# A change to a kernel

A Trainium2 kernel in raw Bass. Each change is traced through the code before it is run; then its result is given, and at the end why.

## The inputs

The reference program's inputs, by name, type and shape:

~~~text
x: float32 [2, 512, 128]
ctx_512: float32 [2, 77, 64]
L0_attn_Wqkv_w: float32 [128, 128]
L0_attn_Wqkv_b: float32 [128]
L0_attn_U: float32 [8, 32]
L0_attn_Wo_w: float32 [128, 128]
L0_xattn_Wq: float32 [128, 128]
L0_xattn_Wkv: float32 [256, 64]
L0_xattn_Wo: float32 [128, 128]
L0_ffn_w1: float32 [8, 352, 128]
L0_ffn_w2: float32 [8, 128, 352]
L0_ffn_w3: float32 [8, 352, 128]
L0_ffn_new_w1: float32 [1, 352, 128]
L0_ffn_new_w2: float32 [1, 128, 352]
L0_ffn_new_w3: float32 [1, 352, 128]
L0_ffn_gate_weight: float32 [8, 128]
L0_ffn_new_gate_weight: float32 [1, 128]
L0_ffn_gate_bias: float32 [1]
L1_attn_W_dt: float32 [128, 128]
L1_attn_b_dt: float32 [128]
L1_attn_W_B: float32 [16, 128]
L1_attn_W_C: float32 [16, 128]
L1_attn_D_param: float32 [128]
L1_attn_A_log: float32 [128, 16]
L1_attn_gamma: float32 [128]
L1_attn_beta: float32 [128]
L1_xattn_Wq: float32 [128, 128]
L1_xattn_bq: float32 [128]
L1_xattn_Wk: float32 [64, 128]
L1_xattn_bk: float32 [128]
L1_xattn_Wv: float32 [64, 128]
L1_xattn_bv: float32 [128]
L1_xattn_Wo: float32 [128, 128]
L1_xattn_bo: float32 [128]
L1_ffn_g1: float32 [128]
L1_ffn_g2: float32 [128]
L1_ffn_wq: float32 [128, 1024]
L1_ffn_wk: float32 [128, 256]
L1_ffn_wv: float32 [128, 256]
L1_ffn_wo: float32 [1024, 128]
L1_ffn_router_w: float32 [128, 8]
L1_ffn_router_b: float32 [8]
L1_ffn_w1: float32 [8, 128, 256]
L1_ffn_w2: float32 [8, 128, 256]
L1_ffn_w3: float32 [8, 256, 128]
L2_attn_WQ: float32 [128, 128]
L2_attn_bQ: float32 [128]
L2_attn_WK: float32 [128, 128]
L2_attn_bK: float32 [128]
L2_attn_WV: float32 [128, 128]
L2_attn_bV: float32 [128]
L2_attn_WO: float32 [128, 128]
L2_attn_bO: float32 [128]
L2_attn_WQr: float32 [8, 16]
L2_attn_WKr: float32 [8, 16]
L2_xattn_Wq: float32 [128, 1024]
L2_xattn_Wk: float32 [64, 1024]
L2_xattn_Wv: float32 [64, 1024]
L2_xattn_Wo: float32 [1024, 128]
L2_xattn_bo: float32 [128]
L2_ffn_router_weight: float32 [32, 128]
L2_ffn_router_bias: float32 [32]
L2_ffn_gate_w: float32 [32, 64, 128]
L2_ffn_up_w: float32 [32, 64, 128]
L2_ffn_down_w: float32 [32, 128, 64]
L2_ffn_shared_gate_w: float32 [128, 128]
L2_ffn_shared_up_w: float32 [128, 128]
L2_ffn_shared_down_w: float32 [128, 128]
L3_attn_proj: float32 [16, 8, 32]
L3_attn_w_qkv: float32 [384, 128]
L3_attn_w_out: float32 [128, 128]
L3_attn_b_out: float32 [128]
L3_attn_gamma: float32 [128]
L3_attn_beta: float32 [128]
L3_attn_w1: float32 [512, 128]
L3_attn_b1: float32 [512]
L3_attn_w2: float32 [128, 512]
L3_attn_b2: float32 [128]
L3_xattn_ln1_g: float32 [128]
L3_xattn_ln1_b: float32 [128]
L3_xattn_ln2_g: float32 [128]
L3_xattn_ln2_b: float32 [128]
L3_xattn_a1_wq: float32 [16, 128, 32]
L3_xattn_a1_wk: float32 [16, 128, 32]
L3_xattn_a1_wv: float32 [16, 128, 32]
L3_xattn_a1_li1_w: float32 [512, 128]
L3_xattn_a1_li1_b: float32 [128]
L3_xattn_a1_lnx_g: float32 [128]
L3_xattn_a1_lnx_b: float32 [128]
L3_xattn_a1_lny_g: float32 [128]
L3_xattn_a1_lny_b: float32 [128]
L3_xattn_a1_ln3_g: float32 [128]
L3_xattn_a1_ln3_b: float32 [128]
L3_xattn_a1_li2_w: float32 [128, 512]
L3_xattn_a1_li2_b: float32 [512]
L3_xattn_a1_li3_w: float32 [512, 128]
L3_xattn_a1_li3_b: float32 [128]
L3_xattn_a2_wq: float32 [16, 128, 32]
L3_xattn_a2_wk: float32 [16, 64, 32]
L3_xattn_a2_wv: float32 [16, 64, 32]
L3_xattn_a2_li1_w: float32 [512, 128]
L3_xattn_a2_li1_b: float32 [128]
L3_xattn_a2_lnx_g: float32 [128]
L3_xattn_a2_lnx_b: float32 [128]
L3_xattn_a2_lny_g: float32 [64]
L3_xattn_a2_lny_b: float32 [64]
L3_xattn_a2_ln3_g: float32 [128]
L3_xattn_a2_ln3_b: float32 [128]
L3_xattn_a2_li2_w: float32 [128, 512]
L3_xattn_a2_li2_b: float32 [512]
L3_xattn_a2_li3_w: float32 [512, 128]
L3_xattn_a2_li3_b: float32 [128]
L3_ffn_W_r: float32 [128, 128]
L3_ffn_W_k: float32 [128, 128]
L3_ffn_W_v: float32 [128, 128]
L3_ffn_mu_r: float32 [128]
L3_ffn_mu_k: float32 [128]
~~~

## The kernel

This version passes the check below. Parts that the changes do not touch are left out, as marked.

~~~python
# ... lines 1 to 3 stand in the diff
from concourse import mybir
from concourse.alu_op_type import AluOpType as ALU
ACT = mybir.ActivationFunctionType
F32 = mybir.dt.float32
BF16 = mybir.dt.bfloat16
U32 = mybir.dt.uint32
AX_X = mybir.AxisListType.X
P = 128
B, S = 2, 512
TOK = B * S
NT = TOK // P
ST = S // P
HEADS = 16
SK = 77
CTX = 64
# ... lines 19 to 22 left out
        self.sem, self.base, self.sent = sem, 0, 0
    def up(self, n=1):
        self.sent += n
        return self.sem
    def at(self, n):
        return self.base + n
def width(pack):
    return sum(cols for _, _, cols in MATRICES[pack])
class Core:
    def __init__(self, nc, ctx):
        self.nc, self.ctx, self.counters = nc, ctx, {}
    def sb(self, name, shape, dt=F32):
        return self.ctx.enter_context(self.nc.sbuf_tensor(name, shape, dt))
    def ps(self, name, shape, dt=F32):
        return self.ctx.enter_context(self.nc.psum_tensor(name, shape, dt))
    def big1(self, a, n):
        return self.big[0][:, a:a + n]
    def big2(self, a, n):
        return self.big[1][:, a:a + n]
    def big3(self, a, n):
        return self.big[2][:, a:a + n]
    def m(self, name):
        return self.matrices[name]
# ... lines 46 to 49 left out
        at = 0
# ... lines 51 to 56 left out
        memory, at = self.memories[pack]
# ... lines 58 to 67 left out
            def _(sp):
                for pack in packs:
                    sp.wait_ge(self.loaded[pack], 16)
def counter(c, name):
    if name not in c.counters:
        c.counters[name] = Signal(c.ctx.enter_context(c.nc.semaphore(name)))
    s = c.counters[name]
    s.base = s.sent
    return s
def seq(eng, step, ins):
    ins.then_inc(step.up(), 1)
    eng.wait_ge(step.sem, step.sent)
# ... lines 80 to 121 left out
def matmul_stream(c, units, load=None):
    nc = c.nc
    product_ready, act_freed, dve_freed = counter(c, "product_ready"), counter(c, "act_freed"), counter(c, "dve_freed")
    dve_step = counter(c, "dve_step")
    freed = []
    count = {"act": 0, "dve": 0}
# ... lines 128 to 146 left out
        def _(act):
            for u, unit in enumerate(units):
                if unit[3] == "act":
                    act.wait_ge(product_ready.sem, product_ready.at(u + 1))
                    unit[4](act, bank(u)).then_inc(act_freed.up(), 1)
        @block.vector
        def _(dve):
            for u, unit in enumerate(units):
                if unit[3] == "dve":
                    dve.wait_ge(product_ready.sem, product_ready.at(u + 1))
                    unit[4](dve, bank(u), dve_step).then_inc(dve_freed.up(), 1)
def act_copy(c, dst, bias=None, scale=1.0, func=None):
# ... lines 159 to 161 left out
        return c.nc.scalar.activation(dst, bank, func or ACT.Identity, bias=0.0 if bias is None else bias, scale=scale)
    return emit
def dve_copy(c, dst, bias=None, row=None):
# ... lines 165 to 171 left out
def halves(c, products, rows, dst, bias=None, first="act"):
    other = "dve" if first == "act" else "act"
    out = []
    for half, who in ((0, first), (1, other)):
# ... lines 176 to 186 left out
    dve_step = counter(c, "dve_step")
# ... lines 188 to 268 left out
def turn(c, src, ntiles, cols, dst):
    nc = c.nc
    turned_ready, act_freed, dve_freed = counter(c, "turned_ready"), counter(c, "act_freed"), counter(c, "dve_freed")
    units = [(k, t) for k in range(cols // P) for t in range(0, ntiles, 4)]
    with nc.Block() as block:
# ... lines 274 to 283 left out
        def _(act):
            for u, (k, t) in enumerate(units):
                if u % 2 == 0:
                    act.wait_ge(turned_ready.sem, turned_ready.at(u + 1))
                    nc.scalar.copy(dst[:, k, t * P:(t + 4) * P], c.bank[u % 8][:, :]).then_inc(act_freed.up(), 1)
        @block.vector
        def _(dve):
            for u, (k, t) in enumerate(units):
                if u % 2:
                    dve.wait_ge(turned_ready.sem, turned_ready.at(u + 1))
                    nc.vector.tensor_copy(dst[:, k, t * P:(t + 4) * P], c.bank[u % 8][:, :]).then_inc(dve_freed.up(), 1)
def attention(c, key_tiles, dk, operands, vop, scale, Y, mask=None, load=None, loaded=None, stacks=None):
    nc = c.nc
    G = 2 if dk == 64 else 4
    turned = dk == 8
    HB = 2 if dk == 64 else 4
    W = P // HB
    M = dk + 1 if turned else dk
    nkt, klen = len(key_tiles), sum(key_tiles)
    groups = [(b, h) for b in range(B) for h in range(0, HEADS, G)]
    rounds = [(g, jb, i) for g in range(len(groups)) for jb in range(G // HB) for i in range(nkt)]
    per_group = G // HB * nkt
    pairs = HB // 2
    nbanks = len(rounds) // nkt
    packed = ST * klen <= S
    units = [(j, tl) for tl in ([list(range(ST))] if packed else [[t] for t in range(ST)]) for j in range(G)]
    U = len(units)
    per_round = U // per_group
    NU = U * len(groups)
    NEP = 4
    SA = c.banks[:, 0:2, :]
    SC = [c.banks[:, 2:4, :], c.banks[:, 4:6, :]]
    OV, DEN = c.bank[6], c.bank[7]
    folded = stacks.folded if stacks else True
    NB = c.banks.rearrange("p i t -> p (i t)")[:, 0:S * 2].bitcast(BF16).rearrange("p (j t) -> p j t", t=S)
    (raw_ready, max_ready, negmax_ready, negmax_turned, negmax_moved, score_ready, exp_ready, value_ready,
     out_moved, out_turned, out_normed, masked_ready, cleared, dve_step) = (counter(c, n) for n in (
         "raw_ready", "max_ready", "negmax_ready", "negmax_turned", "negmax_moved", "score_ready", "exp_ready",
         "value_ready", "out_moved", "out_turned", "out_normed", "masked_ready", "cleared", "dve_step"))
    ones_ready = counter(c, "ones_ready")
    E, EM, OT, MX, RC = c.E, c.EM, c.OT, c.MX[:, 0:G], c.RC
    NM = c.NM.rearrange("p z t (j r) -> p z t j r", j=4)[:, :, :, 0:G]
    if stacks:
        operands = stacks.operands
    def start(i):
        return i * P if mask == "causal" else 0
    def last_key(t):
        return (t + 1) * P if mask == "causal" else klen
    def raw_scores(pe, n):
        g, (j, tl) = n // U, units[n % U]
        if n >= 2:
            pe.wait_ge(max_ready.sem, max_ready.at(n - 1))
        if n >= U and n % U == 0:
            pe.wait_ge(negmax_moved.sem, negmax_moved.at(n // U))
        if loaded and n % (NU // B) == 0:
            pe.wait_ge(loaded[n // (NU // B)].sem, loaded[n // (NU // B)].sent)
        if stacks and n == 0 and stacks.resident:
            pe.wait_ge(*stacks.keys_loaded())
        if stacks and n % U == 0:
            pe.wait_ge(*stacks.first_loaded(g))
# ... lines 344 to 353 left out
    def turn_negmax(pe, g):
        pe.wait_ge(negmax_ready.sem, negmax_ready.at(g + 1))
        for t in range(ST):
            to = slice(t * P, (t + 1) * P)
# ... lines 358 to 363 left out
    def scores(pe, r, between):
        g, jb, i = rounds[r]
        b, ks, n0 = groups[g][0], key_tiles[i], start(i)
        heads = [(jb * HB + x, groups[g][1] + jb * HB + x) for x in range(HB)]
        if r % per_group == 0:
            pe.wait_ge(negmax_moved.sem, negmax_moved.at(g + 1))
            if stacks:
                pe.wait_ge(*stacks.second_loaded(g))
        dst = []
        for x in range(HB):
            pair = r * pairs + x // 2
            if x % 2 == 0 and pair >= 2:
                pe.wait_ge(exp_ready.sem, exp_ready.at(pair - 1))
            dst.append(SC[pair % 2][0:ks, x % 2, n0:S])
        for x, (j, h) in enumerate(heads):
# ... lines 379 to 382 left out
            if folded and x % 2:
                last.then_inc(score_ready.up(), 1)
# ... lines 385 to 388 left out
        for x, (j, h) in enumerate(heads):
            last = nc.tensor.matmul(dst[x], c.pick[:, j, 0:ks], c.NMT[:, g % 2, n0:S], start=False, stop=(mask != "causal"))
            if mask != "causal" and x % 2:
                last.then_inc(score_ready.up(), 1)
        if mask == "causal":
            for x in range(HB):
                last = nc.tensor.matmul(dst[x], c.ident_bf[:], c.before_key[:, 0:S - n0], start=False, stop=True)
                if x % 2:
                    last.then_inc(score_ready.up(), 1)
    def values(pe, r):
        g, jb, i = rounds[r]
        b, ks, n0, n = groups[g][0], key_tiles[i], start(i), r // nkt
# ... lines 401 to 407 left out
        first, end = i == 0, i == nkt - 1
# ... lines 409 to 437 left out
        j, tl = units[n % U]
# ... lines 439 to 449 left out
        hi, lo = NM[:, g % 2, :, :, 0], NM[:, g % 2, :, :, 1]
        seq(dve, dve_step, nc.vector.tensor_scalar(hi, m, -1.0, None, ALU.mult))
        last = nc.vector.scalar_tensor_tensor(out=lo, in0=m, scalar=-1.0, in1=hi, op0=ALU.mult, op1=ALU.subtract)
# ... lines 453 to 456 left out
        tr = DEN[:, :].rearrange("p (t j w) -> p t j w", t=ST, j=HB)
        seq(dve, dve_step, nc.vector.reciprocal(RC[:, n % 2], tr[:, :, :, dk]))
        dst = Y[:, b * ST:(b + 1) * ST, h * dk:(h + HB) * dk].rearrange("p t (j d) -> p t j d", j=HB)
        nc.vector.tensor_tensor(dst, tr[:, :, :, 0:dk], RC[:, n % 2].unsqueeze(3).broadcast_to([P, ST, HB, dk]),
                                ALU.mult).then_inc(out_normed.up(), 1)
    def place(n):
        g, jb, _ = rounds[n * nkt]
        return Y[:, (groups[g][1] + jb * HB) // HB, groups[g][0] * S:(groups[g][0] + 1) * S]
# ... lines 465 to 470 left out
        at = (r - nkt - 1) % nkt * part
        last = nc.vector.reciprocal(OT[:, n % 2, at:at + part], OT[:, n % 2, at:at + part])
# ... lines 473 to 486 left out
    def ended(r):
        return r // nkt if 0 <= r < len(rounds) and r % nkt == nkt - 1 else None
    def move_negmax(dve, g):
        dve.wait_ge(negmax_turned.sem, negmax_turned.at(g + 1))
        if folded:
            nc.vector.tensor_copy(negmax_rows(g), NB[96:98]).then_inc(negmax_moved.up(), 1)
        else:
            nc.vector.tensor_copy(c.NMT[:, g % 2, :], NB[:, 0, :]).then_inc(negmax_moved.up(), 1)
# ... lines 495 to 497 left out
    def ahead(r):
        first = (r + per_group + 1) * per_round
        return list(range(first, min(first + per_round, NU)))
    def next_group(r):
        return r // per_group + 1 if r % per_group == per_group - 1 and r + 1 < R else None
    R = len(rounds)
# ... lines 504 to 506 left out
        later = c.key_later[:].unsqueeze(1).broadcast_to([P, 2, P])
        for pair in range(R * pairs):
# ... lines 509 to 514 left out
    with nc.Block() as block:
        if load:
            block.sync(load)
        if stacks:
            @block.sync
            def _(sp):
# ... lines 521 to 527 left out
                for g in range(2, len(groups)):
                    sp.wait_ge(score_ready.sem, score_ready.at((g - 1) * per_group * pairs))
# ... lines 530 to 541 left out
        def _(pe):
# ... lines 543 to 549 left out
            for r in range(R + 3):
                soon = ahead(r)
                split = per_round // 4 if folded and pairs == 2 and next_group(r) is None else 0
# ... lines 553 to 567 left out
        def _(act):
            for r in range(R + 3):
# ... lines 570 to 573 left out
                ks, n0 = key_tiles[rounds[r][2]], start(rounds[r][2])
                for m in range(pairs):
                    pair = r * pairs + m
                    act.wait_ge(score_ready.sem, score_ready.at(pair + 1))
                    if pair >= NEP:
                        act.wait_ge(value_ready.sem, value_ready.at((pair - NEP) // pairs + 1))
                    nc.scalar.activation(E[pair % NEP][0:ks, :, n0:S], SC[pair % 2][0:ks, :, n0:S], ACT.Exp,
                                         scale=scale).then_inc(exp_ready.up(), 1)
        @block.vector
        def _(dve):
            if turned:
                nc.vector.memset(OV[:, :], 0.0).then_inc(cleared.up(), 1)
# ... lines 586 to 591 left out
            for r in range(R + 3 + nkt):
                if next_group(r) is not None:
                    negmax(dve, next_group(r))
                    move_negmax(dve, next_group(r))
                if not turned and (nkt == 1 or dk == 64):
                    norm_in_place(dve, r)
                for n in ahead(r):
                    reduce_max(dve, n)
                if not turned and nkt > 1 and dk != 64:
# ... lines 601 to 606 stand in the diff
        self.c, self.dk, self.keys, self.resident, self.kv = c, dk, keys, resident, kv
        self.folded = not resident
        self.G = P // dk
        self.per = 3 if dk == 32 else 2
        self.stacks = [tuple(range(a, a + self.per)) for a in range(0, 6, self.per)]
        n = self.leads = len(self.stacks) - 1
        self.first = [counter(c, f"first_stacks_{z}") for z in range(3)]
        self.second = [counter(c, f"last_stack_{z}") for z in range(2)]
        self.all_keys = counter(c, "all_keys")
        view = lambda a, k, heads: a.bitcast(BF16).rearrange("p (k j t) -> p k j t", k=k, j=heads)
        if resident:
            size = resident * B * keys // 2
# ... lines 619 to 625 left out
    def load(self, sp, slot, dram, parts, size, stacks, loaded, b, h):
        for k, products in enumerate(stacks):
            for s, product in enumerate(products):
                src = dram[:, parts[product], h // self.G, b * size:(b + 1) * size].rearrange("(j d) t -> d j t", d=self.dk)
                sp.dma_start(slot[s * self.dk:(s + 1) * self.dk, k, :, 0:size], src).then_inc(loaded.up(16), 16)
    def load_first(self, sp, g, group):
        z, stacks = g % 3, self.stacks[:-1]
# ... lines 633 to 635 left out
    def load_second(self, sp, g, group):
        z, stacks = g % 2, self.stacks[-1:]
# ... lines 638 to 640 left out
    def load_keys(self, sp):
        n = B * self.keys
        for k, products in enumerate(self.stacks):
            dst = self.k_stacks[0][:, k] if k < self.leads else self.k_stacks[1][:, 0]
            for s, product in enumerate(products):
                for x in range(self.G):
                    src = self.c.k_wide[:, K_PARTS[product], 0:self.resident // self.G, 0:n].rearrange("(x d) k t -> x d k t", x=self.G)[x]
                    sp.dma_start(dst[s * self.dk:(s + 1) * self.dk].rearrange("p (k x) t -> p x k t", x=self.G)[:, x], src).then_inc(
                        self.all_keys.up(16), 16)
    def keys_loaded(self):
        return self.all_keys.sem, self.all_keys.at(16 * 6 * self.G)
# ... lines 652 to 677 left out
        counter(c, n) for n in ("product_ready", "high_ready", "rest_ready", "mid_ready", "low_ready"))
    rest = [spans[0][:, z * S:(z + 1) * S] for z in range(3)]
    spans, at, parts = [spans[0][:, 3 * S:]] + spans[1:], 0, []
    for _, _, n, _ in units:
# ... lines 682 to 687 left out
        def _(pe):
            for u, (lhsT, rhs, n, _) in enumerate(units):
                if u >= 8:
                    pe.wait_ge(rest_ready.sem, rest_ready.at(u - 7))
                nc.tensor.matmul(c.bank[u % 8][:, 0:n], lhsT, rhs, start=True, stop=True).then_inc(product_ready.up(), 1)
# ... lines 693 to 712 left out
        def _(pool):
            for u, (_, _, n, _) in enumerate(units):
                pool.wait_ge(mid_ready.sem, mid_ready.at(u + 1))
                nc.gpsimd.tensor_tensor(parts[u][:, 2, 0:n], rest[u % 3][:, 0:n], parts[u][:, 1, 0:n],
                                        ALU.subtract).then_inc(low_ready.up(), 1)
        @block.sync
        def _(sp):
            for u, (_, _, n, dst) in enumerate(units):
                sp.wait_ge(low_ready.sem, low_ready.at(u + 1))
                sp.dma_start(dst, parts[u][:, :, 0:n]).then_inc(c.stored_parts, 16)
                c.nparts += 16
def split_heads(c, qT, kT, n):
    nc = c.nc
    parts_ready, zeros_ready, dve_step = (counter(c, name) for name in ("parts_ready", "zeros_ready", "dve_step"))
# ... lines 727 to 746 left out
        stacks = lambda dram, a, m: dram[:, :, a:a + m].rearrange("(h x d) s t -> x (d s) h t", x=2, d=8)
# ... lines 748 to 755 left out
        def _(dve):
            for b in range(B):
                split(dve, qT[:, b * S:(b + 1) * S], c.q_parts[:, :, b * S:(b + 1) * S], c.rest_q[:, b * S:(b + 1) * S])
                if kT is not None:
                    split(dve, kT[:, b * n:(b + 1) * n], c.k_parts[:, :, b * n:(b + 1) * n], c.rest_k[:, b * n:(b + 1) * n])
        @block.gpsimd
        def _(pool):
            for b in range(B):
                nc.gpsimd.memset(zeroed[:, :, b * S // 2:(b + 1) * S // 2], 0.0).then_inc(zeros_ready.up(), 1)
        @block.scalar
        def _(act):
            keys = c.KH[96:98] if kT is None or n == S else c.KH[96:98].rearrange("p (h t) -> p h t", t=TOK)[:, :, 0:B * n]
            ones = c.ones[96:98, 0:1] if len(keys.shape) == 2 else c.ones[96:98, 0:1].unsqueeze(2)
            nc.scalar.copy(keys, ones.broadcast_to(list(keys.shape)))
# ... lines 770 to 785 left out
    place = lambda u: c.KH[0:96, u * S:(u + 1) * S]
    turned = lambda u: c.banks_bf[u % 8][0:96, :]
# ... lines 788 to 815 left out
        def _(act):
            for u in range(0, B * HEADS // 2, 2):
                act.wait_ge(turned_ready.sem, turned_ready.at(u + 1))
                nc.scalar.copy(place(u), turned(u)).then_inc(act_freed.up(), 1)
# ... lines 820 to 874 left out
        def _(act):
            for half in range(2):
                act.wait_ge(turned_ready.sem, turned_ready.at(half + 1))
                nc.scalar.copy(qT_bf[:, half * S:(half + 1) * S], c.bank_bf[:, 0:S]).then_inc(act_freed.up(), 1)
# ... lines 879 to 883 left out
        def _(pe):
            for t in range(NT):
                nc.tensor.matmul(c.bank[t][:, 0:P], qT_bf[:, t * P:(t + 1) * P], signT,
                                 start=True, stop=True).then_inc(product_ready.up(), 1)
# ... lines 888 to 896 left out
def attention_8(c, key_tiles, dst, scale, load, chunked=False):
    single = len(key_tiles) == 1
    def operands(b, h, folded=False):
        R = 98 if folded else 96
# ... lines 901 to 913 left out
    attention(c, key_tiles, 8, operands, vop, scale, dst, load=load, loaded=c.heads_loaded)
# ... lines 915 to 919 left out
        def _(pe):
            nc.tensor.matmul(c.bank[0][:, 0:P], aT, bT, start=True, stop=True).then_inc(product_ready.up(), 1)
        @block.vector
        def _(dve):
            dve.wait_ge(product_ready.sem, product_ready.at(1))
            nc.vector.tensor_tensor(dst, c.bank[0][:, 0:P], c.m("same_head"), ALU.mult)
# ... lines 926 to 976 left out
        values = c.VH[:, 0:B * HEADS * 36].rearrange("p (t bl i e) -> p t bl i e", t=NT, bl=4, i=4)
        @block.gpsimd
        def _(pool):
            seq(pool, pool_step, nc.gpsimd.memset(values[:, :, :, :, 8], 1.0))
            cut_values(lambda dst, src: seq(pool, pool_step, nc.gpsimd.tensor_copy(dst, src)), (0, 1))
        @block.scalar
        def _(act):
            cut_values(nc.scalar.copy, (2, 3))
    keys = c.big1(2 * TOK, TOK).rearrange("p (t bl i d) -> p t bl i d", t=NT, bl=4, i=4)
    with nc.Block() as block:
        @block.vector
        def _(dve):
            for bl in range(4):
                for cl in range(4):
                    src = c.total[32 * bl:32 * bl + 32].rearrange("p t (i cl d) -> p t i cl d", i=4, cl=4)[:, :, :, cl, :]
                    nc.vector.tensor_copy(keys[32 * cl:32 * cl + 32, :, bl], src)
# ... lines 993 to 1003 left out
        def _(dve):
            nc.vector.tensor_tensor(c.total[:], c.X[:], c.Y8, ALU.add)
    add_and_norm(c, total=c.total, out=c.X, turned=[(c.XT, None, None)])
def cross_kv(c, wk, wv, bk=None, bv=None):
# ... lines 1008 to 1011 left out
    units = [([(wk, ctxT)], P, B * SK, "act", act_copy(c, c.ckT[:], bias=bk))]
# ... lines 1013 to 1023 left out
        def _(pool):
            c.nc.gpsimd.memset(ap, value)
def cross_attention_8(c, wq, wk, wv, wo, bq, bk, bv, bo):
    units, one = cross_kv(c, wk, wv, bk, bv)
# ... lines 1028 to 1034 left out
def moe(c, srcT, parts, cwT_parts, mix, outT, load=None):
    nc = c.nc
    gate_ready, gated, hidden_ready, hidden_used, acc_ready, dve_step, act_mid = (counter(c, n) for n in (
        "gate_ready", "gated", "hidden_ready", "hidden_used", "acc_ready", "dve_step", "act_mid"))
    n = len(parts)
    steps = [(half, k) for half in range(2) for k in range(n)]
    G, U, CW, ACC = c.bank[0:2], c.bank[2:4], c.bank[4:6], c.bank[6]
# ... lines 1042 to 1114 left out
        def _(pe):
            for t in range(NT):
                nc.tensor.matmul(c.bank[0][:, t * 32:t * 32 + E], srcT[:, t * P:(t + 1) * P], w, start=True, stop=True)
# ... lines 1118 to 1141 left out
        def _(act):
            for half in range(2):
                act.wait_ge(cw_turned.sem, cw_turned.at(half + 1))
                nc.scalar.copy(c.cwT[:, half * S:(half + 1) * S], c.bank_bf[0:96, 0:S]).then_inc(act_freed.up(), 1)
# ... lines 1146 to 1148 left out
        last = nc.vector.max(c.top_v[:, t, :], values[:, t, 0:E])
    seq(dve, step, last)
    for t in range(NT):
        last = nc.vector.max_index(c.top_i[:, t, :], c.top_v[:, t, :], values[:, t, 0:E])
# ... lines 1153 to 1159 left out
    E = L0E
# ... lines 1161 to 1179 left out
        def _(act):
            act.wait_ge(biased.sem, biased.at(1))
            nc.scalar.activation(sc, sel, ACT.Sigmoid).then_inc(scored.up(), 1)
# ... lines 1183 to 1192 left out
def layer1_scan(c):
    nc = c.nc
    N = 16
    xnT, dtT, uT = c.big1(0, TOK), c.big1(TOK, TOK), c.big1(2 * TOK, TOK)
    ex, mx = c.big1(3 * TOK, TOK), c.big1(4 * TOK, TOK)
    weights = c.big1(5 * TOK, 96).rearrange("p (k n) -> p k n", k=3)
    bc, mid = (c.big1(6 * TOK + i * S, S)[0:96].bitcast(BF16) for i in range(2))
    rest = c.big1(7 * TOK, TOK)[0:96]
    pick = c.big3(0, N * P)[0:96].bitcast(BF16).rearrange("p (n m) -> p n m", n=2 * N)
# ... lines 1202 to 1230 left out
        def _(pe):
            pe.wait_ge(weights_ready.sem, weights_ready.at(1))
            for z in range(2):
                last = nc.tensor.matmul(c.bank[z][0:96, :], weights.rearrange("p k n -> p (k n)"), xnT[:, z * S:(z + 1) * S], start=True, stop=True)
            last.then_inc(bc_ready.up(), 1)
# ... lines 1236 to 1243 left out
        def _(pool):
            nc.gpsimd.tensor_copy(weights[:, :, 0:N], c.m("L1_WBT").unsqueeze(1).broadcast_to([P, 3, N]))
            nc.gpsimd.tensor_copy(weights[:, :, N:2 * N], c.m("L1_WCT").unsqueeze(1).broadcast_to([P, 3, N])).then_inc(weights_ready.up(), 1)
            nc.gpsimd.tensor_copy(pick[:, 0:N // 2, :], c.pick_id[:, 0:N // 2].unsqueeze(2).broadcast_to([96, N // 2, P]))
# ... lines 1248 to 1269 left out
        def _(act):
            for s, (n, z) in enumerate(steps):
                if s >= 2:
                    act.wait_ge(decay_used.sem, decay_used.at(s - 1))
                nc.scalar.activation(a[:, s % 2, :], dtT[:, z * S:(z + 1) * S], ACT.Exp, scale=c.negA[:, n:n + 1]).then_inc(a_ready.up(), 1)
# ... lines 1275 to 1296 left out
def heads_natural(c, srcT, w, cols, V, width, tiles=NT):
    units = []
# ... lines 1299 to 1313 left out
    V = c.VH[:, 0:NT * 4 * 64].rearrange("p (t h e) -> p t h e", t=NT, h=4)
# ... lines 1315 to 1322 left out
    size = 3 * S // 2
# ... lines 1324 to 1383 left out
    E = L1E
# ... lines 1385 to 1430 left out
        def _(act):
            act.wait_ge(top_done.sem, top_done.at(1))
            nc.scalar.activation(s_(7), s_(7), ACT.Exp).then_inc(weights_done.up(), 1)
# ... lines 1434 to 1453 left out
        def _(pe):
            for half in range(2):
                for kk in range(4):
                    last = nc.tensor.transpose(c.bank[half][:, kk * P:(kk + 1) * P], hT[:, (half * 4 + kk) * P:(half * 4 + kk + 1) * P], c.ident[:])
                last.then_inc(own_ready.up(), 1)
# ... lines 1459 to 1471 left out
    V = c.VH[:, 0:NT * HEADS * 9].rearrange("p (t h e) -> p t h e", t=NT, h=HEADS)
# ... lines 1473 to 1475 left out
    units = halves(c, lambda half: [(c.m("L2_WQ"), x(half))], P, qf, bias=c.col("L2_attn_bQ"))
# ... lines 1477 to 1489 left out
    V = c.VH[0:SK, 0:B * HEADS * 64].rearrange("p (b h e) -> p b h e", b=B, h=HEADS)
    ctxT = c.m("ctxT")[0:CTX]
    split = []
    for kk in range(8):
        cols = slice(kk * P, (kk + 1) * P)
        split.append((c.m("L2x_Wk")[0:CTX, cols], ctxT, B * SK, c.k_wide[:, :, kk, 0:B * SK]))
    for kk in range(8):
        cols = slice(kk * P, (kk + 1) * P)
# ... lines 1498 to 1500 left out
    units = []
# ... lines 1502 to 1508 left out
def layer2_moe(c):
    nc, step = c.nc, counter(c, "dve_step")
    E, NG, PG = L2E, 4, 8
# ... lines 1512 to 1520 left out
        def _(act):
            lg = c.bank[0][:, 0:NT * 32].rearrange("p (t e) -> p t e", t=NT)
            nc.scalar.activation(sc, lg, ACT.Sigmoid).then_inc(scored.up(), 1)
# ... lines 1524 to 1555 left out
    pick = c.pick_expert.rearrange("p e m -> p (e m)")
# ... lines 1557 to 1568 left out
        def _(dve):
            c.nc.vector.tensor_copy(c.pick_expert, c.pick_id[:, 0:n].unsqueeze(2).broadcast_to([96, n, width]))
def feed_forward(c, srcT, w1, b1, w2, b2, base, total, **norm):
    h = c.big1(4 * TOK, 4 * TOK).rearrange("p (k t) -> p k t", k=4)
    units = []
    for k in range(4):
        for half in range(2):
# ... lines 1576 to 1580 left out
def layer3_attention(c):
# ... lines 1582 to 1586 left out
    V = c.VH[:, 0:NT * 4 * 33].rearrange("p (t h e) -> p t h e", t=NT, h=4)
# ... lines 1588 to 1591 left out
    units = halves(c, lambda half: [(w[:, 0:P], c.XT[:, half * S:(half + 1) * S])], P, qT)
# ... lines 1593 to 1598 left out
    with nc.Block() as block:
# ... lines 1600 to 1623 left out
        def _(act):
            for s in range(len(jobs)):
                act.wait_ge(low_ready.sem, low_ready.at(s + 1))
                nc.scalar.activation(tmp[:, s % 4, :], tmp[:, s % 4, :], ACT.Exp).then_inc(e_ready.up(), 1)
    def kv_emit(j, b):
        def emit(dve, bank, step):
            mask = c.m("block_kv")
# ... lines 1631 to 1636 left out
    Y = c.Y8f.rearrange("p (t j h d) -> p t j h d", t=NT, j=4, h=4)
# ... lines 1638 to 1640 left out
        def _(pe):
            for t in range(NT):
                for j in range(4):
                    last = nc.tensor.matmul(c.bank[t % 8][:, j * 36:(j + 1) * 36], qf[:, j, t * P:(t + 1) * P], kv[:, j, t // ST, :], start=True, stop=True)
                last.then_inc(attn_ready.up(), 1)
# ... lines 1646 to 1655 left out
    rows = (c.row("L3_attn_gamma"), c.row("L3_attn_beta"))
# ... lines 1657 to 1662 left out
        def _(dve):
            nc.vector.tensor_tensor(c.X[:], c.X[:], c.XN[:], ALU.add)
    add_and_norm(c, out=c.X, turned=[(c.XT, None, None)])
def layer3_xattn(c):
# ... lines 1667 to 1669 left out
    y = c.big2(0, 4 * TOK).rearrange("p (k t) -> p k t", k=4)
    xn, yn, x3T = c.big3(4 * TOK, TOK), c.big3(5 * TOK, TOK), c.big3(6 * TOK, TOK)
    for a in (1, 2):
        A = f"{L}a{a}_"
        src = c.X if a == 1 else c.total
        add_and_norm(c, base=src, total=src, out=x, rows=(c.row(f"{L}ln{a}_g"), c.row(f"{L}ln{a}_b")))
        turned = [(xn, c.col(A + "lnx_g"), c.col(A + "lnx_b"))]
        if a == 1:
            turned.append((yn, c.col(A + "lny_g"), c.col(A + "lny_b")))
# ... lines 1679 to 1697 stand in the diff
        else:
            V = c.VH[0:SK, 0:B * HEADS * 32].rearrange("p (t h e) -> p t h e", t=B, h=HEADS)
            for b in range(B):
# ... lines 1701 to 1709 stand in the diff
        with nc.Block() as block:
            @block.vector
            def _(dve):
                step = counter(c, "dve_step")
                seq(dve, step, nc.vector.tensor_tensor(c.total[:], c.total[:], x[:], ALU.add))
                if a == 2:
                    nc.vector.tensor_tensor(c.total[:], c.total[:], c.X[:], ALU.add)
    add_and_norm(c, base=c.total, total=c.total, out=c.X, turned=[(c.XT, None, None)])
def context_norm(c, A):
# ... lines 1719 to 1725 left out
    with nc.Block() as block:
        @block.tensor
        def _(pe):
            nc.tensor.matmul(c.bank[0][0:CTX, 0:n], c.ones[0:CTX, 0:CTX], ctxT, start=True, stop=True).then_inc(mean_ready.up(), 1)
# ... lines 1730 to 1739 left out
        def _(dve):
# ... lines 1741 to 1744 left out
            nc.vector.tensor_scalar(r, c.bank[1][0:SK, 0:B], 1.0 / CTX, 1e-5, ALU.mult, ALU.add).then_inc(sq_ready.up(), 1)
# ... lines 1746 to 1753 left out
        def _(pool):
            pool.wait_ge(sq_ready.sem, sq_ready.at(2))
            nc.gpsimd.tensor_tensor(r, r, c.minus_half[0:SK, 0:B], ALU.pow).then_inc(r_ready.up(), 1)
# ... lines 1757 to 1780 left out
    units = []
    for half in range(2):
# ... lines 1783 to 1789 left out
def decoder(nc, dram, out_dram, q_dram, k_dram, q_wide, k_wide):
    with ExitStack() as ctx:
        c = Core(nc, ctx)
        c.dram, c.q_dram, c.k_dram, c.q_wide, c.k_wide = dram, q_dram, k_dram, q_wide, k_wide
# ... lines 1794 to 1797 left out
        c.big = [c.sb("big1", [P, 8 * TOK]), c.sb("big2", [P, 4 * TOK]), c.sb("big3", [P, 8 * TOK])]
# ... lines 1799 to 1801 left out
        c.rows, c.cols = c.sb("rows", [P, P * len(row_names())]), c.sb("cols", [P, sum(n for _, n in col_names())])
# ... lines 1803 to 1806 left out
        for pack, (memory, at) in c.memories.items():
# ... lines 1808 to 1810 left out
        c.loaded = {pack: ctx.enter_context(nc.semaphore(f"loaded_{pack}")) for pack in c.memories}
# ... lines 1812 to 1816 left out
        c.ident, c.key_later, c.minus_later, c.ones = (c.sb(n, [P, P]) for n in ("ident", "key_later", "minus_later", "ones"))
        c.ident_bf = c.sb("ident_bf", [P, P], BF16)
        c.before_key, c.after_query = (c.sb(n, [P, S], BF16) for n in ("before_key", "after_query"))
        pick = c.sb("pick", [P, 4 * P], BF16)
        c.pick = pick[:].rearrange("p (j m) -> p j m", j=4)
        c.zeros_bf = c.sb("zeros_bf", [P, P], BF16)
        c.pick_id = c.sb("pick_id", [96, 32], BF16)
        c.minus_half = c.sb("minus_half", [P, 8])
        E, EM = c.big3(0, 4 * TOK), c.sb("masked_weights", [P, 8 * P])
        c.E = [E[:, i * TOK:(i + 1) * TOK].rearrange("p (x t) -> p x t", x=2) for i in range(4)]
        c.EM = [EM[:, i * 2 * P:(i + 1) * 2 * P].rearrange("p (x t) -> p x t", x=2) for i in range(4)]
        c.OT = c.sb("heads_out", [P, 2 * S])[:].rearrange("p (z t) -> p z t", z=2)
        c.MX = c.sb("maxima", [P, ST * 4])[:].rearrange("p (j t) -> p j t", t=ST)
        c.NM = c.sb("negmax", [P, 2 * ST * P], BF16)[:].rearrange("p (z t r) -> p z t r", z=2, t=ST)
        c.NMT = c.sb("negmaxT", [P, 2 * S], BF16)[:].rearrange("p (z t) -> p z t", z=2)
        c.RC = c.sb("reciprocals", [P, 2 * ST * 4])[:].rearrange("p (z t j) -> p z t j", z=2, t=ST)
        c.stats = c.sb("stats", [P, NT * 6])[:].rearrange("p (t s) -> p t s", t=NT)
        c.mv = c.sb("mean_var", [P, NT * 2])[:].rearrange("p (t s) -> p t s", t=NT)
        c.rstd, c.amax = c.sb("rstd", [P, NT]), c.sb("amax", [P, NT])[:]
        c.small, c.negA = c.sb("small", [P, 8]), c.sb("negA", [P, 16])[:]
        c.small8 = c.sb("small8", [P, 8 * NT])[:].rearrange("p (i t) -> p i t", i=8)
        c.ckT = c.sb("ctx_kT", [P, B * SK])
        bf = lambda ap: ap.bitcast(BF16)
        spare = width("turned") + width("first") + width("early")
# ... lines 1841 to 1865 left out
        c.ctxnT = c.sb("ctx_normed", [CTX, B * SK])
        psum = c.ps("banks", [P, 8 * 512])
        c.banks = psum[:].rearrange("p (i t) -> p i t", i=8)
        c.bank = [psum[:, i * 512:(i + 1) * 512] for i in range(8)]
# ... lines 1870 to 1873 left out
        with nc.Block() as block:
            @block.sync
            def _(sp):
# ... lines 1877 to 1879 left out
                sp.dma_start(c.rows[:], dram["rows"].partition_broadcast(P)).then_inc(vectors_loaded, 16)
                sp.dma_start(c.cols[:], dram["cols"]).then_inc(vectors_loaded, 16)
# ... lines 1882 to 1890 left out
                nc.vector.tensor_copy(c.ident[:], c.m("ident"))
                nc.vector.tensor_copy(c.ident_bf[:], c.m("ident"))
                nc.vector.tensor_copy(c.key_later[:], c.m("later"))
                nc.vector.tensor_scalar(c.minus_later[:], c.m("later"), -1.0, None, ALU.mult)
                nc.vector.tensor_scalar(c.before_key[:, 0:P], c.m("later"), NEG, None, ALU.mult)
# ... lines 1896 to 2019 left out
def build(nc, arrays):
    dram = {name: nc.dram_tensor("in_" + name, v.shape, F32, kind="ExternalInput").ap() for name, v in arrays.items()}
# ... lines 2022 to 2034 left out
~~~

## The check

Each version is built for the chip and then run in the instruction-level simulator with its race detector on. The run must end, and the outputs must be finite and agree with the reference within bounds. A version can fail by a data race, a semaphore race, a deadlock, NaN or inf, wrong values, a read of memory that it has not written, or a refusal by the build. The simulator fills memory that was never written with NaN and refuses most reads of bytes that still belong to an earlier tile. The race detector takes semaphore waits and drains, with what follows from them, as order. Queue order serves between TensorE's matmuls and transposes, except in the row-tile case below; on another engine it does not order a compute instruction's write after an earlier compute instruction's read, whatever the distance. It also counts as data races, when nothing orders them, two engines on one PSUM bank and 32-partition quadrant, reads included; two matmuls from different row tiles of one tiling mode into one bank and quadrant; and two Pool instructions in which different Q7 cores both read or both write the same 16 partitions, the cores being counted from each operand's start partition. A wait on an engine's compute instruction covers its earlier compute instructions. Most reads of SBUF or PSUM bytes last written under another tensor's name are refused, padding included.

## Change 1, to the kernel above

~~~diff
--- before.py
+++ after.py
@@ -1,3 +1,4 @@
+import itertools
 from contextlib import ExitStack
 import numpy as np
 import concourse.bass as bass
@@ -601,6 +602,270 @@
                     norm_in_place(dve, r)
                 if turned and ended(r - 3) is not None:
                     norm_turned(dve, ended(r - 3))
+def row_attention(c, key_tiles, dk, queries, keys, vop, scale, Y, mask=None, load=None):
+    nc = c.nc
+    HB = 2 if dk == 64 else 4
+    W = P // HB
+    turned = dk == 8
+    M = dk + 1 if turned else dk
+    nkt, klen, pairs, NEP = len(key_tiles), sum(key_tiles), HB // 2, 4
+    groups = [(b, k) for b in range(B) for k in range(HEADS // HB)]
+    NG = len(groups)
+    R = NG * nkt
+    packed = ST * klen <= S
+    units = [(j, tl) for tl in ([list(range(ST))] if packed else [[t] for t in range(ST)]) for j in range(HB)]
+    U = len(units)
+    per_round, NU = U // nkt, U * NG
+    RING = c.bank[0:2]
+    SC = [c.banks[:, 2:4, :], c.banks[:, 4:6, :]]
+    OV, DEN = c.bank[6], c.bank[7]
+    E, EM, OT, RC = c.E, c.EM, c.OT, c.RC[:, :, :, 0:HB]
+    apart = 4 // HB
+    MX = c.MX[:, 0:HB]
+    NM = c.NM.rearrange("p z t (j r) -> p z t j r", j=HB)
+    (ring_ready, ring_free, negmax_ready, score_ready, exp_ready, value_ready, out_moved, masked_ready, cleared,
+     dve_step) = (counter(c, n) for n in (
+         "ring_ready", "ring_free", "negmax_ready", "score_ready", "exp_ready", "value_ready", "out_moved",
+         "masked_ready", "cleared", "dve_step"))
+    filled, emptied = itertools.count(), itertools.count()
+    maxima_turned, sums_turned = {}, {}
+    upper = lambda ap: ap.bitcast(BF16).rearrange("p (t two) -> p t two", two=2)[:, :, 1]
+    def start(i):
+        return i * P if mask == "causal" else 0
+    def last_key(t):
+        return (t + 1) * P if mask == "causal" else klen
+    def ended(r):
+        return r // nkt if 0 <= r < R and r % nkt == nkt - 1 else None
+    def next_group(r):
+        return r // nkt + 1 if r % nkt == nkt - 1 and r // nkt + 1 < NG else None
+    def ahead(r):
+        first = (r + nkt + 1) * per_round
+        return list(range(first, min(first + per_round, NU)))
+    def place(n):
+        b, k = groups[n]
+        return Y[:, k, b * S:(b + 1) * S]
+    def raw_scores(pe, u):
+        (b, k), (j, tl) = groups[u // U], units[u % U]
+        rows = slice(W * j, W * j + W)
+        q, ks = upper(queries(b, k)), upper(keys(b, k))
+        n = next(filled)
+        if n >= 2:
+            pe.wait_ge(ring_free.sem, ring_free.at(n - 1))
+        for x, t in enumerate(tl):
+            last = nc.tensor.matmul(RING[n % 2][:, x * klen:x * klen + last_key(t)], q[rows, t * P:(t + 1) * P],
+                                    ks[rows, 0:last_key(t)], start=True, stop=mask != "causal")
+        if mask == "causal":
+            t = tl[0]
+            last = nc.tensor.matmul(RING[n % 2][:, t * P:(t + 1) * P], c.ident_bf[:], c.after_query[:, S - P:S], start=False, stop=True)
+        last.then_inc(ring_ready.up(), 1)
+    def turn_negmax(pe, g):
+        n = next(filled)
+        maxima_turned[g] = n
+        pe.wait_ge(negmax_ready.sem, negmax_ready.at(g + 1))
+        if n >= 2:
+            pe.wait_ge(ring_free.sem, ring_free.at(n - 1))
+        to = RING[n % 2][:, 0:S // 2].bitcast(BF16)
+        for t in range(ST):
+            last = nc.tensor.transpose(to[:, t * P:(t + 1) * P], c.NM[:, g % 2, t, :], c.ident_bf[:])
+        last.then_inc(ring_ready.up(), 1)
+    def scores(pe, r):
+        g, i = r // nkt, r % nkt
+        b, k = groups[g]
+        size, n0 = key_tiles[i], start(i)
+        q, ks = queries(b, k), keys(b, k)
+        if i == 0:
+            pe.wait_ge(ring_free.sem, ring_free.at(maxima_turned[g] + 1))
+        for j in range(HB):
+            pair = r * pairs + j // 2
+            if j % 2 == 0 and pair >= 2:
+                pe.wait_ge(exp_ready.sem, exp_ready.at(pair - 1))
+            rows = slice(W * j, W * j + W)
+            nc.tensor.matmul(SC[pair % 2][0:size, j % 2, n0:S], ks[rows, i * P:i * P + size], q[rows, n0:S], start=True, stop=False)
+        for j in range(HB):
+            pair = r * pairs + j // 2
+            rows = slice(W * j, W * j + W)
+            last = nc.tensor.matmul(SC[pair % 2][0:size, j % 2, n0:S], c.pick[rows, apart * j, 0:size], c.NMT[rows, g % 2, n0:S],
+                                    start=False, stop=mask != "causal")
+            if mask != "causal" and j % 2:
+                last.then_inc(score_ready.up(), 1)
+        if mask == "causal":
+            for j in range(HB):
+                pair = r * pairs + j // 2
+                last = nc.tensor.matmul(SC[pair % 2][0:size, j % 2, n0:n0 + P], c.ident_bf[:], c.before_key[:, 0:P], start=False, stop=True)
+                if j % 2:
+                    last.then_inc(score_ready.up(), 1)
+    def weights(r, j):
+        pair = r * pairs + j // 2
+        return E[pair % NEP][0:key_tiles[r % nkt], j % 2, :], EM[pair % NEP][:, j % 2, :]
+    def values(pe, r):
+        g, i = r // nkt, r % nkt
+        b, k = groups[g]
+        size, n0, first, end = key_tiles[i], start(i), i == 0, i == nkt - 1
+        pe.wait_ge(exp_ready.sem, exp_ready.at((r + 1) * pairs))
+        if first and g:
+            pe.wait_ge(out_moved.sem, out_moved.at(g))
+        if r == 0 and turned:
+            pe.wait_ge(cleared.sem, cleared.at(1))
+        if mask == "future" and first:
+            nc.tensor.matmul(OV[:, :], c.zeros_bf[:], c.after_query[:, :], start=True, stop=False, skip_group_check=True)
+        for j in range(HB):
+            e, _ = weights(r, j)
+            out = OV[W * j:W * j + M]
+            if mask != "future":
+                last = nc.tensor.matmul(out[:, n0:S], vop(b, HB * k + j, i), e[:, n0:S], start=first, stop=end)
+            elif not first:
+                nc.tensor.matmul(out[:, 0:i * P], vop(b, HB * k + j, i), e[:, 0:i * P], start=False, stop=False, skip_group_check=True)
+        if not turned:
+            for j in range(HB):
+                e, _ = weights(r, j)
+                last = nc.tensor.matmul(DEN[W * j:W * j + W, n0:S], c.ones[0:size, 0:W], e[:, n0:S], start=first, stop=end)
+        if mask == "future":
+            pe.wait_ge(masked_ready.sem, masked_ready.at((r + 1) * pairs))
+            for j in range(HB):
+                _, em = weights(r, j)
+                last = nc.tensor.matmul(OV[W * j:W * j + M, i * P:(i + 1) * P], vop(b, HB * k + j, i), em, start=False, stop=False,
+                                        skip_group_check=True)
+            if end:
+                last = nc.tensor.matmul(OV[:, :], c.zeros_bf[:], c.after_query[:, :], start=False, stop=True, skip_group_check=True)
+        last.then_inc(value_ready.up(), 1)
+    def turn_sums(pe, g):
+        n = next(filled)
+        sums_turned[g] = n
+        pe.wait_ge(out_moved.sem, out_moved.at(g + 1))
+        if n >= 2:
+            pe.wait_ge(ring_free.sem, ring_free.at(n - 1))
+        for t in range(ST):
+            last = nc.tensor.transpose(RING[n % 2][:, t * P:(t + 1) * P], OT[:, g % 2, t * P:(t + 1) * P], c.ident[:])
+        last.then_inc(ring_ready.up(), 1)
+    def spread_inverses(pe, g):
+        n = next(filled)
+        pe.wait_ge(ring_free.sem, ring_free.at(max(n - 1, sums_turned[g] + 1)))
+        for t in range(ST):
+            last = nc.tensor.transpose(RING[n % 2][:, t * P:(t + 1) * P], RC[:, g % 2, t].unsqueeze(2).broadcast_to([P, HB, W]), c.ident[:])
+        last.then_inc(ring_ready.up(), 1)
+    def reduce_max(dve, u):
+        j, tl = units[u % U]
+        n = next(emptied)
+        dve.wait_ge(ring_ready.sem, ring_ready.at(n + 1))
+        if packed:
+            src, dst = RING[n % 2][:, 0:ST * klen].rearrange("p (t m) -> p t m", t=ST), MX[:, j, :]
+        else:
+            src, dst = RING[n % 2][:, 0:last_key(tl[0])], MX[:, j, tl[0]:tl[0] + 1]
+        nc.vector.tensor_reduce(dst, src, AX_X, ALU.max).then_inc(ring_free.up(), 1)
+        return n
+    def negmax(dve, g, n):
+        dve.wait_ge(ring_free.sem, ring_free.at(n + 1))
+        m = MX.rearrange("p j t -> p t j")
+        hi, lo = NM[:, g % 2, :, :, 0], NM[:, g % 2, :, :, 1]
+        seq(dve, dve_step, nc.vector.tensor_scalar(hi, m, -1.0, None, ALU.mult))
+        nc.vector.scalar_tensor_tensor(out=lo, in0=m, scalar=-1.0, in1=hi, op0=ALU.mult, op1=ALU.subtract).then_inc(negmax_ready.up(), 1)
+    def move_negmax(dve, g):
+        n = next(emptied)
+        dve.wait_ge(ring_ready.sem, ring_ready.at(n + 1))
+        nc.vector.tensor_copy(c.NMT[:, g % 2, :], RING[n % 2][:, 0:S // 2].bitcast(BF16)).then_inc(ring_free.up(), 1)
+    def invert_sums(dve, g):
+        n = next(emptied)
+        dve.wait_ge(ring_ready.sem, ring_ready.at(n + 1))
+        tr = RING[n % 2].rearrange("p (t j w) -> p t j w", t=ST, j=HB)
+        if not turned:
+            nc.vector.reciprocal(RC[:, g % 2], tr[:, :, :, 0]).then_inc(ring_free.up(), 1)
+            return
+        b, k = groups[g]
+        seq(dve, dve_step, nc.vector.reciprocal(RC[:, g % 2], tr[:, :, :, dk]))
+        dst = Y[:, b * ST:(b + 1) * ST, HB * k * dk:HB * (k + 1) * dk].rearrange("p t (j d) -> p t j d", j=HB)
+        nc.vector.tensor_tensor(dst, tr[:, :, :, 0:dk], RC[:, g % 2].unsqueeze(3).broadcast_to([P, ST, HB, dk]), ALU.mult).then_inc(
+            ring_free.up(), 1)
+    def normalise(dve, g):
+        n = next(emptied)
+        dve.wait_ge(ring_ready.sem, ring_ready.at(n + 1))
+        nc.vector.tensor_tensor(place(g), place(g), RING[n % 2][:, :], ALU.mult).then_inc(ring_free.up(), 1)
+    def move_out(act, g):
+        act.wait_ge(value_ready.sem, value_ready.at((g + 1) * nkt))
+        if g >= 2:
+            act.wait_ge(ring_free.sem, ring_free.at(sums_turned[g - 2] + 1))
+        if turned:
+            nc.scalar.copy(OT[:, g % 2, :], OV[:, :]).then_inc(out_moved.up(), 1)
+        else:
+            nc.scalar.copy(place(g), OV[:, :])
+            nc.scalar.copy(OT[:, g % 2, :], DEN[:, :]).then_inc(out_moved.up(), 1)
+    with nc.Block() as block:
+        if load:
+            block.sync(load)
+        @block.tensor
+        def _(pe):
+            for u in range(U):
+                raw_scores(pe, u)
+            for u in range(U, min(U + per_round, NU)):
+                raw_scores(pe, u)
+            turn_negmax(pe, 0)
+            for r in range(R + 4):
+                soon = ahead(r)
+                half = len(soon) // 2
+                if r < R:
+                    scores(pe, r)
+                for u in soon[:half]:
+                    raw_scores(pe, u)
+                if next_group(r) is not None:
+                    turn_negmax(pe, next_group(r))
+                if 0 <= r - 1 < R:
+                    values(pe, r - 1)
+                for u in soon[half:]:
+                    raw_scores(pe, u)
+                if ended(r - 3) is not None:
+                    turn_sums(pe, ended(r - 3))
+                if not turned and ended(r - 4) is not None:
+                    spread_inverses(pe, ended(r - 4))
+        @block.scalar
+        def _(act):
+            for r in range(R + 2):
+                if ended(r - 2) is not None:
+                    move_out(act, ended(r - 2))
+                if r >= R:
+                    continue
+                size, n0 = key_tiles[r % nkt], start(r % nkt)
+                for pair in range(r * pairs, (r + 1) * pairs):
+                    act.wait_ge(score_ready.sem, score_ready.at(pair + 1))
+                    if pair >= NEP:
+                        act.wait_ge(value_ready.sem, value_ready.at((pair - NEP) // pairs + 1))
+                    nc.scalar.activation(E[pair % NEP][0:size, :, n0:S], SC[pair % 2][0:size, :, n0:S], ACT.Exp,
+                                         scale=scale).then_inc(exp_ready.up(), 1)
+        @block.vector
+        def _(dve):
+            if turned:
+                nc.vector.memset(OV[:, :], 0.0).then_inc(cleared.up(), 1)
+            for u in range(U):
+                n = reduce_max(dve, u)
+            negmax(dve, 0, n)
+            for u in range(U, min(U + per_round, NU)):
+                n = reduce_max(dve, u)
+            move_negmax(dve, 0)
+            for r in range(R + 4):
+                soon = ahead(r)
+                half = len(soon) // 2
+                if next_group(r) is not None:
+                    negmax(dve, next_group(r), n)
+                for u in soon[:half]:
+                    n = reduce_max(dve, u)
+                if next_group(r) is not None:
+                    move_negmax(dve, next_group(r))
+                for u in soon[half:]:
+                    n = reduce_max(dve, u)
+                if ended(r - 3) is not None:
+                    invert_sums(dve, ended(r - 3))
+                if not turned and ended(r - 4) is not None:
+                    normalise(dve, ended(r - 4))
+        @block.gpsimd
+        def _(pool):
+            if mask != "future":
+                return
+            later = c.key_later[:].unsqueeze(1).broadcast_to([P, 2, P])
+            for pair in range(R * pairs):
+                i = pair // pairs % nkt
+                pool.wait_ge(exp_ready.sem, exp_ready.at(pair + 1))
+                if pair >= NEP:
+                    pool.wait_ge(value_ready.sem, value_ready.at((pair - NEP) // pairs + 1))
+                nc.gpsimd.tensor_tensor(EM[pair % NEP], E[pair % NEP][:, :, i * P:(i + 1) * P], later, ALU.mult).then_inc(
+                    masked_ready.up(), 1)
 Q_PARTS, K_PARTS = (0, 0, 1, 1, 0, 2), (0, 1, 0, 1, 2, 0)
 class HeadStacks:
     def __init__(self, c, dk, keys, resident=0, kv=lambda h: h):
@@ -1679,19 +1944,18 @@
         add_and_norm(c, base=x, total=x, out=c.XN, turned=turned)
         if a == 2:
             context_norm(c, A)
+        wq, wk, wv = c.m(f"a{a}_wq"), c.m(f"a{a}_wk"), c.m(f"a{a}_wv")
+        klen = S if a == 1 else SK
+        Q = c.big1(0, 4 * TOK).rearrange("p (k t) -> p k t", k=4)
+        K = c.big1(4 * TOK, 4 * B * klen).rearrange("p (k t) -> p k t", k=4)
         units = []
-        wq, wk, wv = c.m(f"a{a}_wq"), c.m(f"a{a}_wk"), c.m(f"a{a}_wv")
-        split = []
         for kk in range(4):
             cols = slice(kk * P, (kk + 1) * P)
-            for b in range(B):
-                rows = slice(b * S, (b + 1) * S)
-                split.append((wq[:, cols], xn[:, rows], S, c.q_wide[:, :, kk, rows]))
-                if a == 1:
-                    split.append((wk[:, cols], yn[:, rows], S, c.k_wide[:, :, kk, rows]))
-            if a == 2:
-                split.append((wk[0:CTX, cols], c.ctxnT[:], B * SK, c.k_wide[:, :, kk, 0:B * SK]))
-        project_split(c, split, [c.big3(0, 3 * TOK), c.big1(0, 8 * TOK), c.big2(0, 4 * TOK)])
+            units += halves(c, lambda half, cols=cols: [(wq[:, cols], xn[:, half * S:(half + 1) * S])], P, Q[:, kk])
+            if a == 1:
+                units += halves(c, lambda half, cols=cols: [(wk[:, cols], yn[:, half * S:(half + 1) * S])], P, K[:, kk])
+            else:
+                units.append(([(wk[0:CTX, cols], c.ctxnT[:])], P, B * SK, "act", act_copy(c, K[:, kk])))
         if a == 1:
             V = c.VH[:, 0:NT * HEADS * 32].rearrange("p (t h e) -> p t h e", t=NT, h=HEADS)
             units += heads_natural(c, yn, wv, 512, V, 32)
@@ -1701,9 +1965,10 @@
                 emit = (lambda dst: lambda dve, bank, step: nc.vector.tensor_copy(dst, bank.rearrange("p (h d) -> p h d", d=32)))(V[:, b, :, 0:32])
                 units.append(([(c.ctxnT[:, b * SK:(b + 1) * SK], wv[0:CTX, :])], SK, S, "dve", emit))
         matmul_stream(c, units)
-        attention(c, [P] * ST if a == 1 else [SK], 32, None,
-                  (lambda b, h, i: V[:, b * ST + i, h, :]) if a == 1 else (lambda b, h, i: V[:, b, h, :]),
-                  32.0 ** -0.5, y, mask="future" if a == 1 else None, stacks=HeadStacks(c, 32, S if a == 1 else SK))
+        row_attention(c, [P] * ST if a == 1 else [SK], 32, lambda b, k: Q[:, k, b * S:(b + 1) * S],
+                      lambda b, k: K[:, k, b * klen:(b + 1) * klen],
+                      (lambda b, h, i: V[:, b * ST + i, h, :]) if a == 1 else (lambda b, h, i: V[:, b, h, :]),
+                      32.0 ** -0.5, y, mask="future" if a == 1 else None)
         add_and_norm(c, add=project_out(c, y, c.m(f"a{a}_li1"), 4), bias=c.row(A + "li1_b"), base=x, total=c.total, out=c.XN,
                      turned=[(x3T, c.col(A + "ln3_g"), c.col(A + "ln3_b"))])
         feed_forward(c, x3T, c.m(f"a{a}_li2"), c.col(A + "li2_b", 4), c.m(f"a{a}_li3"), c.row(A + "li3_b"), c.total, c.total, norm=None)
~~~

### Trace

1. The hunks in order.
 - Import hunk: adds `itertools`.
 - New `row_attention`: PSUM banks 0 and 1 become a ring (`ring_ready`, `ring_free`, indices from `filled` and `emptied`). Banks 2 to 5 hold scores, 6 and 7 outputs and sums. It uses `c.E`, `c.EM`, `c.OT`, `c.RC`, `c.MX`, `c.NM`, `c.NMT` and `c.pick`.
 - Projection hunk in `layer3_xattn`: `project_split` goes; Q and K are written as fp32 into `big1`.
 - Call hunk: `attention(... stacks=HeadStacks(...))` becomes `row_attention(...)` with `mask="future"` for a = 1 and None for a = 2.

2. Sizes for a = 1: dk = 32, HB = 4, W = M = 32, nkt = 4, klen = 512, pairs = 2. There are 8 groups, so R = 32. `packed` is `4 * 512 <= 512`, false, so U = 16 units with j fastest; per_round = 4, NU = 128. For a = 2: klen = 77, packed (308 <= 512), U = 4, nkt = 1, per_round = 4, R = 8.

3. Projections. Q takes `big1` columns 0 to 4·TOK and K takes 4·TOK onward, 4·2·512 = 4·TOK for a = 1, ending exactly at 8·TOK. `xn`, `yn` and `x3T` lie in `big3` from 4·TOK up, while E ends at 4·TOK. Every K and Q slice is written by the units of `matmul_stream` before `row_attention` opens its block. The `cols=cols` default keeps the lambdas from late binding.

4. Could row tiles collide in the score banks? Head j uses rows 32j to 32j+31. For r = 0, pairs 0 and 1 put j = 0, 1, 2, 3 into banks 2, 3, 4, 5. The second loop, `c.pick[rows, apart * j, 0:size]`, uses the same row tile and bank per j. For r = 1, pairs 2 and 3 map back identically because pairs is 2. Each bank therefore meets one row tile, and queue order serves there. The `start=True` clears hit separate banks too.

5. Could row tiles collide in the ring? Fill n goes to bank n % 2 and waits `ring_free.at(n - 1)`, the release of fill n-2. Fill 18 (unit 18, j = 2) waits for 17 releases, so fill 16 has been computed and reduced. No two fills share a bank unordered.

6. Do producer and consumer indices match? The PE fills 16 units, then units 16 to 19, then `turn_negmax(pe, 0)` (fill 20). The DVE empties 16, calls `negmax`, empties 4, then `move_negmax` (index 20). At r = 3 the PE order is units 32, 33, negmax of group 1, values, units 34, 35. The DVE order is `negmax`, 32, 33, `move_negmax`, 34, 35. In the tail both put sums first and inverses second. The indices agree. The PE needs `negmax_ready` only after fills the DVE can release, so no cycle appears.

7. Is MX safe? `negmax` ends with `scalar_tensor_tensor(out=lo, in0=m, ...)`, where `m = MX.rearrange("p j t -> p t j")` covers all of MX. It only does `.then_inc(negmax_ready.up(), 1)`; `seq` waits for the earlier `tensor_scalar`, not for this instruction.
 The next DVE call in the prologue is `reduce_max(dve, 16)`, unit (j = 0, t = 0). It waits `ring_ready.at(17)` and writes `MX[:, 0, 0:1]`, bytes that the previous instruction reads.

8. Does `ring_ready` 17 imply that read has ended? Fill 16 on the PE waits only `ring_free.at(15)`, the reductions of units 0 to 14. `negmax_ready` is first waited on in `turn_negmax(pe, 0)`, fill 20, later on the PE. So fill 16 may complete before the `scalar_tensor_tensor` starts. Unit 17 waits `ring_free` 16, the reduction of unit 15, also before `negmax`; it writes `MX[:, 1, 0:1]` just as unordered. Fill 18 waits for the release by reduction 16, which covers the earlier DVE instruction, so only two writes per group are exposed.

9. Does DVE queue order close it? The check states that, on engines other than TensorE, queue order does not order a write after an earlier read. The Trainium skill's Vector page describes a DRAIN between DVE operations but warns it is not a data-visibility fence, and the detector counts only waits and explicit drains. No drain and no wait that covers the earlier read lies between these two instructions.

10. What protected MX before? In `attention`, `raw_scores` had `if n >= U and n % U == 0: pe.wait_ge(negmax_moved.sem, negmax_moved.at(n // U))`. A new group's scores, and hence its reductions, thus came after the previous maxima had been consumed. In the steady loop, `move_negmax` also followed `negmax` directly. The new function has no such wait and places reductions between the two. The overlap repeats at r = 3, with units 32 and 33, and in a = 2, where unit 4 writes `MX[:, 0, :]` after `negmax(dve, 0, n)`.

11. Remaining places.
 - NM slot g % 2: rewritten after `move_negmax` of g-2 has waited for its transposes.
 - NMT: `move_negmax` waits on a transpose issued after the older score matmuls, and a wait on the PE covers those.
 - OT: `move_out` waits `ring_free.at(sums_turned[g - 2] + 1)`.
 - RC: its reuse follows the `ring_ready` wait in `normalise` of g-2.
 - E and EM slots: guarded by `value_ready` of round r-2, incremented by that round's last matmul.
 - OV and DEN: rewritten after `out_moved.at(g)`, and that increment sits on the second copy.
 - Pool operands all start at partition 0, so cores keep their own partitions.

12. NM layout: with HB = 4, `(j r)` gives r = 32, so hi and lo land on rows 32j and 32j+1, inside row tile j. The lines that fill `c.pick` and the idle NM columns are left out. Truncated bf16 raw scores alter only the subtracted maximum, which normalisation cancels. No value fault shows.

13. Forecast: the version fails by a data race on `c.MX`, between the read by `scalar_tensor_tensor` in `negmax(dve, 0, n)` and the `tensor_reduce` write of unit 16. No wait joins them on any schedule, and it is met in the first call. Nothing in the printed lines suggests an earlier build refusal.

Verdict before the run: it fails with a data race (chance of passing: 6 in 100).

### Result

The version was refused by the build.

~~~text
AssertionError: matmul: the stationary operand (lhsT) lowers to [[32, 128], [1, 4], [0, 32]], which must be a [K, M] pattern with exactly one free dimension (got 3 dims including the partition dim); slice or rearrange lhsT so its free dims merge (the compiler back end: "RHS AP can only have one free dimension")
  line 1968, in layer3_xattn: row_attention(c, [P] * ST if a == 1 else [SK], 32, lambda b, k: Q[:, k, b * S:(b + 1) * S],
  line 794, in row_attention: @block.tensor
  line 817, in _: spread_inverses(pe, ended(r - 4))
  line 744, in spread_inverses: last = nc.tensor.transpose(RING[n % 2][:, t * P:(t + 1) * P], RC[:, g % 2, t].unsqueeze(2).broadcast_to([P, HB, W]), c.ident[:])
~~~

## Trying a fix

The refused operand is `RC[:, g % 2, t].unsqueeze(2).broadcast_to([P, HB, W])` in `spread_inverses`: partition step 32, four heads at step 1, then 32 repeats at step 0. Steps 1 and 0 cannot merge, but `lhsT` may have only one free dimension. The added transpose line set this off. A repair can feed each head's inverse separately: `[P, 1]` repeated W times has one free dimension and fills that head's 32 output partitions. Expanding into `OT` would make `move_out` wait for the inverses, which at nkt = 1 the PE issues after a `values` call that waits for that move. Steps 7 to 10's unordered `c.MX` read and write in `negmax` would come next; waiting there for `negmax_ready` mends every caller.

~~~diff
--- before.py
+++ after.py
@@ -742,5 +742,7 @@
         pe.wait_ge(ring_free.sem, ring_free.at(max(n - 1, sums_turned[g] + 1)))
         for t in range(ST):
-            last = nc.tensor.transpose(RING[n % 2][:, t * P:(t + 1) * P], RC[:, g % 2, t].unsqueeze(2).broadcast_to([P, HB, W]), c.ident[:])
+            for j in range(HB):
+                last = nc.tensor.matmul(RING[n % 2][W * j:W * j + W, t * P:(t + 1) * P], RC[:, g % 2, t, j:j + 1].broadcast_to([P, W]),
+                                        c.ident[:], start=True, stop=True)
         last.then_inc(ring_ready.up(), 1)
     def reduce_max(dve, u):
@@ -760,4 +762,5 @@
         seq(dve, dve_step, nc.vector.tensor_scalar(hi, m, -1.0, None, ALU.mult))
         nc.vector.scalar_tensor_tensor(out=lo, in0=m, scalar=-1.0, in1=hi, op0=ALU.mult, op1=ALU.subtract).then_inc(negmax_ready.up(), 1)
+        dve.wait_ge(negmax_ready.sem, negmax_ready.at(g + 1))
     def move_negmax(dve, g):
         n = next(emptied)
~~~

Each stationary operand becomes 128 partitions by one free dimension of 32 at step 0, and sixteen matmuls fill the same bank with the same values. The last one still raises `ring_ready` once, so ring counts hold. The new DVE wait follows its own increment and cannot deadlock. The remaining risks are a refusal of the zero step in a stationary operand, a fault in vector code not yet built, and left-out contents of `c.pick` and `c.NM`. Chance of passing: 77 in 100.

The patched version passed the check.

The run confirms that the per-head matmuls build and give values within bounds; the patched version was not run on a chip. The patch cures the refused operand and keeps the change. Of the `c.MX` accesses named above, only the read is in `negmax`; the write is in `reduce_max`. No run tested the added `negmax_ready` wait alone, so no run proves the race or the need for the wait.

## Why change 1 failed

The message itself gives the rule: a stationary operand has one free dimension. Two adjacent free dimensions like these, of 4 and 32 elements, merge only if the outer step equals the inner step times the inner count; here 1 is not 0 * 32. In the printed lines of `attention`, the broadcast `RC` is an input of a vector `tensor_tensor`, where this rule does not apply. The refusal comes while the program is being built: with nkt = 4 the call is first reached at r = 7.

On a chip. The build refuses this version, so no program exists and nothing reaches a chip.

The trace in hindsight. The operand in `spread_inverses` was visited by no step. Step 6 counted its ring fill and step 11 its `RC` reuse, but neither wrote down its access pattern. Step 13 then assumed "Nothing in the printed lines suggests an earlier build refusal". The cue was a head dimension beside a zero-step repeat on a TensorE stationary operand.

The race on `c.MX` in steps 7 to 10 was never shown by a run, because the build stopped first; step 13's "it is met in the first call" is therefore false. By the check's stated rule on queue order the suspicion is sound. The patched version orders that read before the next reduction by the wait in `negmax`, and passed with both hunks in place.

To carry over. When a change feeds a view, broadcast or not, to TensorE as the stationary operand (the lhsT of a matmul or the data input of a transpose), write out its [step, count] pairs and check that the free dims merge into one, before tracing semaphores.
